# A change to a kernel

A Trainium2 kernel in raw Bass for eight cores. Each change is traced through the code before it is run; then its result is given, and at the end why.

## The inputs

From the reference program:

~~~python
kernel_name = 'mk_seq_postln_d2_jaxref_r8_e6acd0'
~~~

The reference program's inputs, by name, type and shape, before any split over the cores:

~~~text
L0_attn_x: float32 [16, 256, 256]
L0_attn_Wqkv: float32 [768, 256]
L0_attn_Wproj: float32 [256, 256]
L0_ffn_gate_w: float32 [704, 256]
L0_ffn_up_w: float32 [704, 256]
L0_ffn_down_w: float32 [256, 704]
L0_ffn_gate_s: float32 [704]
L0_ffn_up_s: float32 [704]
L0_ffn_down_s: float32 [256]
L1_attn_W_qkv: float32 [8192, 256]
L1_attn_W_z: float32 [4096, 256]
L1_attn_W_a: float32 [32, 256]
L1_attn_W_b: float32 [32, 256]
L1_attn_conv_w: float32 [8192, 1, 4]
L1_attn_A_log: float32 [32]
L1_attn_dt_bias: float32 [32]
L1_attn_norm_w: float32 [128]
L1_attn_W_out: float32 [256, 4096]
L1_ffn_gate_W_packed: int32 [2048, 128]
L1_ffn_gate_scales: float32 [2048, 8]
L1_ffn_up_W_packed: int32 [2048, 128]
L1_ffn_up_scales: float32 [2048, 8]
L1_ffn_down_W_packed: int32 [256, 1024]
L1_ffn_down_scales: float32 [256, 64]
~~~

## The kernel

This version passes the check below. Parts that the changes do not touch are left out, as marked.

~~~python
from contextlib import ExitStack
import concourse.bass as bass
from concourse import mybir
P = 128
F32 = mybir.dt.float32
F32R = mybir.dt.float32r
F16 = mybir.dt.float16
F8 = mybir.dt.float8e4
I32 = mybir.dt.int32
U8 = mybir.dt.uint8
SIGNS = 0x80808080 - (1 << 32)
ALU = mybir.AluOpType
# ... lines 13 to 16 left out
class Norm:
    def __init__(self, ctx, nc, name, tiles, groups=1, strided=False):
        def sb(what, shape):
            return ctx.enter_context(nc.sbuf_tensor(f"{name}_{what}", shape, F32))
# ... lines 21 to 53 left out
    def tensor(self, nc, pe, X, pair, ident, u, odd_even):
        step = self.groups * P if self.strided else P
        for k in range(self.tiles):
            pe.wait_ge(self.s_xn, u * self.tiles + k + 1)
            for kk in range(2):
                cols = slice(kk, 256, 2) if odd_even else slice(kk * P, kk * P + P)
# ... lines 60 to 71 left out
def softmax_attention(nc, c, X, XT, XH, XL, xT, w_qkv, w_proj, NB, constants, later, s_later, packed, values):
# ... lines 73 to 75 left out
    with ExitStack() as ctx:
        def sb(name, shape, dt=F32):
            return ctx.enter_context(nc.sbuf_tensor("sa_" + name, shape, dt))
        bank = ctx.enter_context(nc.psum_tensor("sa_banks", [P, 8, 512], F32))
# ... lines 80 to 86 left out
        S = sb("scores", [P, 4, 384])
# ... lines 88 to 93 left out
        norm = Norm(ctx, nc, "sa_norm", 2, groups=2)
# ... lines 95 to 176 left out
        def _(pe):
# ... lines 178 to 190 left out
            def score(n):
                b, ct, e, pair = heads(n)
# ... lines 193 to 225 left out
            def cross(n):
                b, ct, e, pair = heads(n)
# ... lines 228 to 247 left out
            def turn_sums(g):
# ... lines 249 to 251 left out
                else:
                    pe.wait_ge(s["v_kept"], 2)
# ... lines 254 to 283 left out
                norm.tensor(nc, pe, X, rows_turned(b), c["ident"], b, False)
# ... lines 285 to 292 left out
        def _(act):
            a = nc.scalar
            a.preload_act_table(ACT.Exp)
            def keep_q(b):
                act.wait_ge(s["q_done"], b + 1)
                for e in range(2):
                    a.activation(qz[:, b, :, e, :], bank[:, SUMS, :].rearrange("p (k t) -> p k t", k=2), ACT.Copy, scale=c["parity"][:, e:e + 1]).then_inc(s["q_kept"], 1)
            def keep_k(b):
                act.wait_ge(s["k_done"], b + 1)
                for e in range(2):
                    a.activation(kz[:, b, :, e, :], bank[:, ROWS, :].rearrange("p (k t) -> p k t", k=2), ACT.Identity,
                                 scale=row_of[:, e:e + 1], bias=minus_of[:, 1 - e:2 - e]).then_inc(s["k_kept"], 1)
            def keep_v(b, at):
# ... lines 306 to 308 left out
                a.activation(V[:, b, :, :, 0:16], bank[:, at, :].rearrange("p (k h d) -> p k h d", k=2, d=16), ACT.Copy).then_inc(s["v_kept"], 1)
# ... lines 310 to 319 left out
            def weigh(j):
                if j < UNITS:
# ... lines 322 to 325 left out
                    a.activation(ET[:, j % ETS, :, 0:384], bank[:, at:at + 2, 0:384], ACT.Exp, scale=-1.0).then_inc(s["exps"], 1)
                if j % 2 and 3 <= j <= UNITS + 1:
# ... lines 328 to 331 left out
                    a.activation(OT[:, g % 2, :], bank[:, SUMS, 0:256], ACT.Copy).then_inc(s["sums_kept"], 1)
            def out_turn(b):
# ... lines 334 to 336 left out
                a.activation(aoT[:, :, :], bank[:, banks("out_turn", b)[0], :].rearrange("p (k t) -> p k t", k=2), ACT.Copy).then_inc(s["aoT"], 1)
# ... lines 338 to 345 left out
        def _(dve):
            v = nc.vector
            def score(n):
                b, ct, e, pair = heads(n)
# ... lines 350 to 364 left out
            def weigh(j):
                if j % 2 and 5 <= j <= UNITS + 3:
# ... lines 367 to 374 left out
                    v.tensor_tensor(ao[:, :, :].rearrange("p t (c j e d) -> p c e t j d", c=2, j=4, e=2)[:, ct, e, :, :, :], rows[:, :, :, 0:16],
                                    rsum[:, g % 2, :, :].unsqueeze(3).to_broadcast([P, 2, 4, 16]), ALU.mult).then_inc(s["ao"], 1)
# ... lines 377 to 379 left out
            def out_project(b):
# ... lines 381 to 386 left out
                norm.vector_stats(nc, dve, X, b)
                norm.vector_var(nc, dve, b)
            def turn_rows(b):
                norm.vector_rows(nc, dve, X, b)
            def low_rows(b):
                norm.vector_low(nc, dve, rows_turned(b), XH, XL, b)
            def nothing(i):
                pass
# ... lines 395 to 400 stand in the diff
            v.tensor_copy(c["ident16"][:, :], c["ident"][:, :])
            dve.wait_ge(s["k_done"], 1)
            dve.wait_ge(s["parities"], 1)
            for e in range(2):
                v.tensor_scalar(kz[:, 0, :, e, :], bank[:, ROWS, :].rearrange("p (k t) -> p k t", k=2), row_of[:, e:e + 1], minus_of[:, 1 - e:2 - e],
                                ALU.mult, ALU.add).then_inc(s["k_kept"], 1)
            dve.wait_ge(s["cleared"], 2)
            steps(score, turn, weigh, nothing, out_project, turn_rows, low_rows)
def gated_ffn(nc, name, c, X, XT, XH, XL, wgu, wd, scaled_by, sizes, func, gate_scale, up_scale, down_scale, odd_even, out, s_stored, ahead=None, ready=None):
# ... lines 410 to 413 left out
    with ExitStack() as ctx:
        def sb(what, shape, dt=F32):
            return ctx.enter_context(nc.sbuf_tensor(f"{name}_{what}", shape, dt))
        bank = ctx.enter_context(nc.psum_tensor(name + "_banks", [P, 8, 512], F32))
# ... lines 418 to 422 left out
        norm = Norm(ctx, nc, name + "_norm", 4)
# ... lines 424 to 454 left out
        def _(pool):
            g = nc.gpsimd
            for i in range(IT):
# ... lines 458 to 461 left out
                else:
# ... lines 463 to 471 left out
                    g.tensor_tensor(dnw[:, i % 2, :], dn, scales[:, 2, i // 2 * 256:i // 2 * 256 + 256], ALU.mult).then_inc(s["w_scaled"], 1)
# ... lines 473 to 478 left out
        def _(sp):
            if out is not None:
                for k in range(2):
                    sp.wait_ge(norm.s_xn, 2 * k + 2)
# ... lines 483 to 522 left out
                norm.tensor(nc, pe, X, tail_banks, c["ident"], 0, odd_even)
        @block.scalar
        def _(act):
            a = nc.scalar
            def split(i):
# ... lines 528 to 535 left out
                a.activation(dH[0:m, i % RING, :], dn, ACT.Copy).then_inc(s["w_high"], 1)
            def high(i):
# ... lines 538 to 541 left out
                a.activation(hH[0:m, i % HRING, :], h[0:m, i % 2, :], ACT.Copy).then_inc(s["h_high"], 1)
            for i in range(2):
                split(i)
            for i, m in enumerate(sizes):
# ... lines 546 to 548 left out
                scale = whole_scale if gate_scale is None else gate_scale[0:m, i:i + 1]
                a.activation(gact[0:m, i % 2, :], bank[0:m, i % 2, :], func, scale=scale).then_inc(s["gate_kept"], 1)
# ... lines 551 to 560 left out
        def _(dve):
# ... lines 562 to 585 left out
            for half in range(2):
                dve.wait_ge(s["down_half"], half + 1)
                tiles = slice(2 * half, 2 * half + 2)
                src, rows = bank[:, 4 + 2 * half:6 + 2 * half, 0:256], X[:, tiles, :]
                if down_scale is not None:
                    v.tensor_tensor(scaled[:, tiles, :], src, down_scale[:, :].unsqueeze(1).to_broadcast([P, 2, 256]), ALU.mult).then_inc(s["scaled"], 1)
                    dve.wait_ge(s["scaled"], half + 1)
                    src = scaled[:, tiles, :]
                    v.tensor_tensor(rows, src, rows, ALU.add).then_inc(s["res"], 1)
                else:
                    v.scalar_tensor_tensor(rows, src, whole_scale, rows, ALU.mult, ALU.add).then_inc(s["res"], 1)
# ... lines 597 to 639 left out
K, Q, V0, V1 = range(4)
LEVELS = 7
TURNS = LEVELS - 1
class Decays:
    def __init__(self, ctx, nc, c, XT, w_ab, ab_rows, bank, spare, nbeta, NT, scratch):
        self.nc, self.c, self.XT, self.bank, self.nbeta, self.NT = nc, c, XT, bank, nbeta, NT
        self.tmp = spare[:, 0, 0:4 * NT * 32].rearrange("p (k t h) -> p k t h", k=4, t=NT)
        self.cols = spare[:, 1, 0:NT * 32]
# ... lines 648 to 653 left out
    def sync_store(self, sp):
        sp.wait_ge(self.s["kept"], 1)
        for tt in range(self.NT):
            sp.dma_start(self.scratch[tt // 2, :, tt % 2, :], self.turned[tt * 32:tt * 32 + 32, :]).then_inc(self.s_scratch, 16)
# ... lines 658 to 673 left out
    def tensor_turn(self, pe):
        self.nc.tensor.transpose(self.bank[:, 3, 0:P], self.cols, self.c["ident"][:, :]).then_inc(self.s["turned"], 1)
    def scalar_row(self, act):
        self.nc.scalar.activation(self.row[:, 2, :], self.row[:, 1, :], ACT.Exp).then_inc(self.s["scalar"], 1)
    def scalar_exp(self, act):
# ... lines 679 to 683 left out
        a.activation(ex, ex, ACT.Exp, scale=-1.0).then_inc(s["scalar"], 1)
        a.activation(self.tmp[:, 3, :, :], self.ab[:, :, 32:64], ACT.Exp, scale=-1.0).then_inc(s["scalar"], 1)
    def scalar_log(self, act):
        act.wait_ge(self.s["scalar"], 3)
        self.nc.scalar.activation(self.tmp[:, 2, :, :], self.tmp[:, 1, :, :], ACT.Ln, bias=self.c["one"][:, 0:1]).then_inc(self.s["scalar"], 1)
    def scalar_decays(self, act):
        act.wait_ge(self.s["vector"], 3)
        self.nc.scalar.activation(self.cols.rearrange("p (t h) -> p t h", t=self.NT), self.tmp[:, 1, :, :], ACT.Exp, scale=-1.0).then_inc(self.s["scalar"], 1)
    def scalar_rows(self, act):
        act.wait_ge(self.s["turned"], 1)
        self.nc.scalar.activation(self.turned[:, :], self.bank[:, 3, 0:P], ACT.Copy).then_inc(self.s["kept"], 1)
# ... lines 695 to 698 left out
    def vector_logs(self, dve):
# ... lines 700 to 703 left out
        v.tensor_tensor(tmp[:, 1, :, :], tmp[:, 0, :, :], self.row[:, 2, :].unsqueeze(1).to_broadcast([P, self.NT, 32]), ALU.mult).then_inc(s["vector"], 1)
    def vector_beta(self, dve):
        v, s, tmp = self.nc.vector, self.s, self.tmp
        dve.wait_ge(s["scalar"], 4)
        v.tensor_scalar(tmp[:, 3, :, :], tmp[:, 3, :, :], -1.0, -1.0, ALU.mult, ALU.add).then_inc(s["vector"], 1)
        dve.wait_ge(s["vector"], 4)
        v.reciprocal(self.nbeta[:, :, :], tmp[:, 3, :, :]).then_inc(s["vector"], 1)
def linear_attention(nc, c, X, XT, XH, XL, scratch, w_in, w_out, taps, first_loads, MP2, moves, NH, NP, next_weights):
    N = NH
    NT = 4 * NP
    COPIES = 96
    with ExitStack() as ctx:
        def sb(name, shape, dt=F32):
            return ctx.enter_context(nc.sbuf_tensor(name, shape, dt))
        def sem(name):
            return ctx.enter_context(nc.semaphore(name))
        bank = ctx.enter_context(nc.psum_tensor("delta_banks", [P, 8, 512], F32))
        nbeta = sb("neg_beta_all", [P, NT, 32])
        w, wH, wL, cw, w_ab, ab_rows = first_loads
        wz = sb("w_z_head", [P, 2, 256])
        wzH, wzL = sb("w_z_high", [P, 2, 256], F32R), sb("w_z_low", [P, 2, 256], F32R)
        wo = sb("w_out_head", [P, 2, 256])
        woH, woL = sb("w_out_high", [P, 2, 256], F32R), sb("w_out_low", [P, 2, 256], F32R)
        cv = sb("conv_out", [P, 4, 512])
# ... lines 728 to 735 stand in the diff
        D = sb("decay", [P, 4, 384])
        M16 = sb("m16", [P, 2, 512], F16)
        Y16 = sb("y16", [P, LEVELS, 2, 512], F16)
        X16 = sb("x16", [P, 2, 512], F16)
        T16 = sb("t16", [P, 2, 512], F16)
        pair = sb("pair_columns", [P, P], F16)
        TR = sb("t_last", [P, 2, 512], F32R)
        VT2 = sb("v_rows", [P, 2, 2, 512])
        VR2 = sb("v_rounded", [P, 2, 512], F32R)
# ... lines 745 to 755 left out
        y = sb("y_rows", [P, 2, 512])
        yT = XT
        yH, yL = sb("y_cols_high", [P, 2, 512], F32R), sb("y_cols_low", [P, 2, 512], F32R)
        decays = Decays(ctx, nc, c, XT, w_ab, ab_rows, bank, sq, nbeta, NT, scratch)
# ... lines 760 to 766 stand in the diff
        s = {k: sem("s_" + k) for k in names}
        block = ctx.enter_context(nc.Block())
        YB, XB, WB, PB = 0, (1, 2), 3, (4, 5, 6, 7)
        blocks = [slice(k * P, k * P + P) for k in range(4)]
        def rows_bank(h, half):
            return XB[half] if h == N - 1 else WB
        def turned_banks(t):
            k = (PB[K], YB)[t]
# ... lines 775 to 779 left out
        def keys_bank(m, b, part):
            return (YB, WB)[part] if m == 0 and b else PB[K + part]
        def sums_bank(which):
            return bank[:, PB[which], 0:4 * COPIES].rearrange("p (t n) -> p t n", t=4)
        narrow = [slice(k * 64, k * 64 + 64) for k in range(4)]
# ... lines 785 to 806 left out
        def _(sp):
            for i in range(NH + 3):
# ... lines 809 to 822 left out
                if 0 < i < NH:
                    if i >= 2:
                        sp.wait_ge(s["scanned"], i * 4)
                    sp.dma_start(aspread[:, :, :].rearrange("p (b j) n -> p b (j n)", b=2),
                                 scratch[0][:, 2 * i:2 * i + 2, :, :].rearrange("b j t n -> b (j t n)").unsqueeze(0).to_broadcast([P, 2, 512])).then_inc(s["spread"], 16)
# ... lines 828 to 839 left out
        def _(pool):
            g = nc.gpsimd
            def seeds(m):
                if m:
# ... lines 844 to 851 stand in the diff
                                          ALU.is_equal, 0.0, base=0, channel_multiplier=-1)
                ins.then_inc(s["seeded"], 1)
            def kqv_low(m):
                pool.wait_ge(s["kqv_high"], m)
# ... lines 856 to 859 left out
            def square(m, which):
                pool.wait_ge(s["silu_done"], m * 4 + K + which + 1)
                if m:
# ... lines 863 to 877 stand in the diff
            def y_low(o):
                pool.wait_ge(s["y_high"], o + 1)
                g.tensor_tensor(yL[:, :, :], yT[:, :, :], yH[:, :, :], ALU.subtract).then_inc(s["y_low"], 1)
            def gain_pow(o):
                pool.wait_ge(s["gain_in"], o + 1)
                g.tensor_tensor(ogp[:, :], og[:, :], c["mhalf"][:, 0:8], ALU.pow).then_inc(s["gain_pow"], 1)
            def gain_pow_last(t):
                pool.wait_ge(s["gain_in"], N + t)
                cols = slice(4 * t, 4 * t + 4)
                g.tensor_tensor(ogp[:, cols], og[:, cols], c["mhalf"][:, 0:4], ALU.pow).then_inc(s["gain_pow"], 1)
            def next_scaled(i):
# ... lines 889 to 892 left out
                by = scales[:, 0:2, i * P:i * P + P].unsqueeze(2).to_broadcast([P, 2, 2, P])
                g.tensor_tensor(next_whole(i), codes[:, :, :, i * P:i * P + P], by, ALU.mult).then_inc(s["next_scaled"], 1)
            def scale_rows(o):
                pool.wait_ge(s["gain_done"], o + 1)
                pool.wait_ge(s["y_raw"], o * 2 + 2)
                for t in range(2):
                    rows_t = y[:, t, :].rearrange("p (k d) -> p k d", k=4)
                    g.tensor_tensor(rows_t, rows_t, gain[:, 4 * t:4 * t + 4].unsqueeze(2).to_broadcast([P, 4, P]), ALU.mult).then_inc(s["y_scaled"], 1)
            def minus_i(n):
                for half in range(2):
                    blk = MP2[:, n % 3, :, 0, half * 256:half * 256 + P]
                    ins = g.affine_select(blk, blk, [[0, 4], [1, P]], ALU.not_equal, -1.0, base=0, channel_multiplier=-1)
                ins.then_inc(s["minus_i"], 1)
            def m16(m):
                pool.wait_ge(s["mp_done"], m * 4 + 3)
                if m:
                    pool.wait_ge(s["y_ready"], m * LEVELS)
                for k in range(2):
                    g.affine_select(M16[:, k, :].rearrange("p (k t) -> p k t", k=4), MP2[:, m % 3, :, 0, k * 256:k * 256 + P], [[0, 4], [1, P]],
                                    ALU.not_equal, 1.0, base=0, channel_multiplier=-1).then_inc(s["m16_done"], 1)
            def front():
                g.memset(pair[:, :], 1.0).then_inc(s["pair"], 1)
                pool.wait_ge(s["pair"], 1)
# ... lines 916 to 944 stand in the diff
                scale_rows(before)
                wo_low(before)
                gain_pow_last(0)
# ... lines 948 to 951 left out
                for u in range(2):
                    after.gpsimd_rstd(nc, pool, c["mhalf"], u)
            steps(front, step, drain)
        @block.scalar
        def _(act):
            a = nc.scalar
            def scale_out(m, ct):
# ... lines 959 to 961 left out
                if m and ct in (K, Q):
                    act.wait_ge(s["kk_done"], m * 2)
                a.activation(cv[:, ct, :], bank[:, PB[ct], :], ACT.Copy, scale=cw[:, m % 2, ct, 3:4]).then_inc(s["conv_scaled"], 1)
            def kqv_high(m):
                act.wait_ge(s["kqv_loaded"], m * 16)
                act.wait_ge(s["proj"], m * 4)
                a.activation(wH[:, :, :], w[:, :, :], ACT.Copy).then_inc(s["kqv_high"], 1)
            def z_high(m):
# ... lines 970 to 972 left out
                a.activation(wzH[:, :, :], wz[:, :, :], ACT.Copy).then_inc(s["z_high"], 1)
            def wo_high(o):
# ... lines 975 to 977 left out
                a.activation(woH[:, :, :], wo[:, :, :], ACT.Copy).then_inc(s["out_high"], 1)
            def y_high(o):
# ... lines 980 to 982 left out
                a.activation(yH[:, :, :], yT[:, :, :], ACT.Copy).then_inc(s["y_high"], 1)
            def y_high_last(t):
                act.wait_ge(s["yT_kept"], (N - 1) * 2 + t + 1)
                act.wait_ge(s["out_done"], (N - 1) * 2)
                a.activation(of_half(yH, t), of_half(yT, t), ACT.Copy).then_inc(s["y_high"], 1)
            def next_high(i):
                act.wait_ge(s["next_scaled"], i + 1)
                a.activation(wH[:, i, :], w[:, i, :], ACT.Copy).then_inc(s["next_high"], 1)
            def silu(m, ct):
                act.wait_ge(s["conv_done"], m * 4 + ct + 1)
                a.activation(cv[:, ct, :], cv[:, ct, :], ACT.Silu).then_inc(s["silu_done"], 1)
            def norm_of(m, which):
                act.wait_ge(s["ss_done"], m * 2 + which + 1)
                a.activation(norm[:, 4 * which:4 * which + 4], sums_bank(which)[:, :, 0], ACT.Identity, bias=c["eps6"][:, 0:1]).then_inc(s["norm_done"], 1)
            def keep_v(m, half):
# ... lines 998 to 1006 stand in the diff
                    act.wait_ge(s["yT_kept"], (h - 1) * 2)
                a.activation(zs[:, h % 2, j, :], bank[:, 6 + j, :], ACT.Silu).then_inc(s["zs_done"], 1)
            def keep_o(h, t):
# ... lines 1010 to 1015 left out
                if b == WB:
                    a.activation(y[:, t, :], bank[:, b, :], ACT.Copy)
# ... lines 1018 to 1020 left out
            def keep_first(h, again):
                name = "w0b" if again else "w0a"
                act.wait_ge(s[name], h + 1)
                a.activation(W0[:, :], bank[:, WB, :], ACT.Copy).then_inc(s[name + "_kept"], 1)
            def round_v(h):
                act.wait_ge(s["v2_kept"], h + 1)
                a.activation(VR1[:, :], VT2[:, h % 2, 1, :], ACT.Copy).then_inc(s["v2_rounded"], 1)
# ... lines 1028 to 1034 left out
            def keep_x(n, lv):
# ... lines 1036 to 1038 left out
                a.activation(halves(flat(X16), lv, 0), packed(bank[:, XB[0], :], lv), ACT.Copy).then_inc(s["x_kept"], 1)
            def keep_t(n, lv):
                act.wait_ge(s["xt_ready"], n * TURNS + lv)
                a.activation(halves(flat(T16), lv, 1), packed(bank[:, XB[1], :], lv), ACT.Copy).then_inc(s["t_kept"], 1)
# ... lines 1043 to 1120 left out
        def _(dve):
            v = nc.vector
            def conv(m, ct, lag):
                raw = bank[:, PB[ct], :].rearrange("p (s t) -> p s t", s=2)
                acc = cv[:, ct, :].rearrange("p (s t) -> p s t", s=2)
# ... lines 1126 to 1129 left out
                v.scalar_tensor_tensor(acc[:, :, lag:256], raw[:, :, 0:256 - lag], cw[:, m % 2, ct, 3 - lag:4 - lag],
                                       acc[:, :, lag:256], ALU.mult, ALU.add).then_inc(s["conv_done" if lag == 3 else "conv_step"], 1)
            def scan(m, k):
                if k == 0:
                    if m:
                        dve.wait_ge(s["spread"], m * 16)
                    else:
                        dve.wait_ge(decays.s["cast"], 1)
                    dve.wait_ge(s["seeded"], m + 1)
# ... lines 1139 to 1147 stand in the diff
                    dve.wait_ge(s["scanned"], m * 4 + 4)
                    if m >= 3:
                        dve.wait_ge(s["o_done"], (m - 2) * 2)
                for part in range(2):
                    v.tensor_tensor(MP2[:, m % 3, 2 * b:2 * b + 2, part, :], bank[:, keys_bank(m, b, part), 0:384].unsqueeze(1).to_broadcast([P, 2, 384]),
                                    D[:, 2 * b:2 * b + 2, :], ALU.mult).then_inc(s["mp_done"], 1)
            def factors(h):
                return fq[:, h % 2, :, :, :].rearrange("p t b j -> p (t b j)")
            def gain_input(h):
                dve.wait_ge(s["y_raw"], h * 2 + 2)
                v.tensor_tensor(og[:, :], oss[:, :], f2[:, h % 2, :], ALU.mult).then_inc(s["gain_step"], 1)
                dve.wait_ge(s["gain_step"], h + 1)
                v.tensor_scalar(og[:, :], og[:, :], 1.0 / 128, 1e-6, ALU.mult, ALU.add).then_inc(s["gain_in"], 1)
            def gain_input_last(t):
                h, cols = N - 1, slice(4 * t, 4 * t + 4)
                dve.wait_ge(s["y_raw"], h * 2 + t + 1)
                v.tensor_tensor(og[:, cols], oss[:, cols], f2[:, h % 2, cols], ALU.mult).then_inc(s["gain_step"], 1)
                dve.wait_ge(s["gain_step"], N + t)
                v.tensor_scalar(og[:, cols], og[:, cols], 1.0 / 128, 1e-6, ALU.mult, ALU.add).then_inc(s["gain_in"], 1)
            def gain_of_last(t):
                cols = slice(4 * t, 4 * t + 4)
                dve.wait_ge(s["gain_pow"], N + t)
                v.tensor_tensor(gain[:, cols], ogp[:, cols], factors(N - 1)[:, cols], ALU.mult).then_inc(s["gain_done"], 1)
            def gain_of(h):
# ... lines 1172 to 1181 stand in the diff
                dve.wait_ge(s["q_step"], h + 1)
                v.tensor_tensor(f2[:, h % 2, :], factors(h), factors(h), ALU.mult).then_inc(s["q_fac"], 1)
            def scale_last(t):
                dve.wait_ge(s["gain_done"], N + t)
# ... lines 1186 to 1188 left out
                v.tensor_tensor(by_k[0], by_k[1], gain[:, 4 * t:4 * t + 4].unsqueeze(2).to_broadcast([P, 4, P]), ALU.mult).then_inc(s["y_scaled"], 1)
            def gated_last(t):
# ... lines 1191 to 1194 left out
                v.scalar_tensor_tensor(of_half(yT, t), turned_banks(t), c["norm_w"][:, 0:1], of_half(zs[:, h % 2, :, :], t), ALU.mult, ALU.mult).then_inc(s["yT_kept"], 1)
# ... lines 1196 to 1208 left out
            def gated(h, j):
# ... lines 1210 to 1213 left out
                v.scalar_tensor_tensor(yT[:, j, :], bank[:, 6 + j, :], c["norm_w"][:, 0:1], zs[:, h % 2, j, :], ALU.mult, ALU.mult).then_inc(s["yT_kept"], 1)
# ... lines 1215 to 1218 left out
            def mask(n, lv):
                dve.wait_ge(s["y_ready"], n * LEVELS + lv + 1)
                if n == 0 and lv == 3:
                    dve.wait_ge(s["filled"], 1)
                v.tensor_tensor(Y16[:, lv, :, :].rearrange("p g (b two s) -> p g b two s", two=2, s=1 << lv)[:, :, :, 0, :],
                                bank[:, YB, :].rearrange("p (g b s) -> p g b s", g=2, s=1 << lv),
                                packed(c["level"][:, lv, :], lv).unsqueeze(1).to_broadcast([P, 2, 256 >> lv, 1 << lv]), ALU.mult).then_inc(s["y_masked"], 1)
            def first_t(n):
                dve.wait_ge(s["m16_done"], n * 2 + 2)
                if n:
                    dve.wait_ge(s["xt_ready"], n * TURNS)
                v.tensor_tensor(T16[:, :, :].rearrange("p g (k t) -> p (g k) t", k=4), M16[:, :, :].rearrange("p g (k t) -> p (g k) t", k=4),
                                pair[:, :].unsqueeze(1).to_broadcast([P, 8, P]), ALU.mult).then_inc(s["t_first"], 1)
            def residual(h, half):
                dve.wait_ge(s["r2" if half else "r1"], h + 1)
                if half:
                    dve.wait_ge(s["v2_kept"], h + 1)
                v.tensor_tensor(RR[:, :], bank[:, WB, :], VT2[:, h % 2, half, :], ALU.add).then_inc(s["r2_kept" if half else "r1_kept"], 1)
            def solved(h, half):
                dve.wait_ge(s["c2" if half else "c1"], h + 1)
                v.tensor_tensor(W[:, half, :], bank[:, WB, :], W0[:, :], ALU.add).then_inc(s["w2_kept" if half else "w1_kept"], 1)
            def carried(h):
                dve.wait_ge(s["v2"], h + 1)
                rows = VT2[:, h % 2, 1, :]
                v.tensor_tensor(rows, bank[:, WB, :], rows, ALU.add).then_inc(s["v2_kept"], 1)
            def front():
                v.memset(seed[:, :, P:2 * P], 0.0)
                identities(v, 0, 3)
                conv(0, K, 1)
                conv(0, K, 2)
                decays.vector_inputs(dve)
                conv(0, K, 3)
                decays.vector_logs(dve)
                decays.vector_beta(dve)
                for lag in (1, 2, 3):
# ... lines 1254 to 1260 stand in the diff
                    conv(0, V0, lag)
                matrices(0, 0)
                matrices(0, 1)
                for lag in (1, 2, 3):
                    conv(0, V1, lag)
            def step(n):
# ... lines 1267 to 1271 left out
                ahead(conv, K, 1)
                ahead(conv, K, 2)
                ahead(conv, K, 3)
                ahead(conv, Q, 1)
                solving(residual, 0)
                ahead(conv, Q, 2)
                output(gain_of)
                ahead(conv, Q, 3)
# ... lines 1280 to 1287 left out
                now(mask, 3)
                ahead(conv, V1, 2)
                ahead(conv, V1, 3)
                ahead(scan, 0)
# ... lines 1292 to 1298 stand in the diff
                ahead(scan, 2)
                now(mask, 5)
                ahead(scan, 3)
                ahead(matrices, 0)
# ... lines 1303 to 1346 left out
        def _(pe):
            t = nc.tensor
            def project(m, ct):
                if ct == K and m:
                    pe.wait_ge(s["kqv_low"], m)
                if ct in (K, Q) and m:
                    pe.wait_ge(s["mp_done"], m * 4)
                elif m:
                    pe.wait_ge(s["v_kept"], m * 2 - (1 if ct == V0 else 0))
                for kk in range(2):
                    for k, (a, b) in enumerate(((wH, XH), (wH, XL), (wL, XH))):
                        ins = t.matmul(bank[:, PB[ct], :], a[:, kk, ct * P:ct * P + P], b[:, kk, :], start=kk == 0 and k == 0, stop=kk == 1 and k == 2)
                ins.then_inc(s["proj"], 1)
            def sums(m, which):
                pe.wait_ge(s["sq_done"], m * 2 + which + 1)
                pe.wait_ge(s["conv_done"], m * 4 + K + which + 1)
# ... lines 1363 to 1374 stand in the diff
                    pe.wait_ge(s["added"], (m - 3) * 2 + half + 1)
                for k in range(4):
                    b, j = k // 2, k % 2
                    last = t.transpose(bank[:, 6 + half, blocks[k]], cv[:, V0 + j, b * 256 + half * P:b * 256 + half * P + P], c["ident"][:, :])
# ... lines 1379 to 1385 stand in the diff
                    pe.wait_ge(s["mp_done"], m * 4 + 2)
# ... lines 1387 to 1396 stand in the diff
                pe.wait_ge(s["zs_done"], (h + 1) * 2 + j + 1 if h + 1 < N else N * 2)
                for b in range(2):
                    for tt in range(2):
                        o = (2 * b + tt) * P
                        ins = t.transpose(bank[:, 6 + j, o:o + P], y[:, tt, blocks[2 * b + j]], c["ident"][:, :])
                ins.then_inc(s["y_turned"], 1)
            def out_tile(b, tt, to):
                o, n = (2 * b + tt) * P, 0
                for j in range(2):
                    for rows, w_rows in ((yH, woH), (yH, woL), (yL, woH)):
                        last = t.matmul(to, rows[:, j, o:o + P], w_rows[:, j, :], start=n == 0, stop=n == 5)
                        n += 1
                return last
            def out_product(h, b, tiles=(0, 1)):
# ... lines 1411 to 1413 left out
                for tt in tiles:
# ... lines 1415 to 1417 left out
            def out_product_last(tt):
                pe.wait_ge(s["out_low"], N)
                pe.wait_ge(s["y_low"], N + tt)
# ... lines 1421 to 1424 left out
            def y_turn_last(tt):
                pe.wait_ge(s["y_scaled"], (N - 1) * 2 + tt + 1)
                pe.wait_ge(s["mp_done"], N * 4)
# ... lines 1428 to 1431 left out
            def gate(h, j):
# ... lines 1433 to 1436 left out
                else:
                    pe.wait_ge(s["v_kept"], N * 2)
# ... lines 1439 to 1443 left out
            def level_left(n, lv):
                if lv == 0:
                    pe.wait_ge(s["m16_done"], n * 2 + 2)
# ... lines 1447 to 1472 left out
            def front():
                project(0, K)
                decays.tensor_project(pe)
                project(0, Q)
                decays.tensor_cast(pe)
                decays.tensor_turn(pe)
                project(0, V0)
# ... lines 1480 to 1486 stand in the diff
                for k in range(4):
                    last = t.matmul(bank[:, to, blocks[k]], lhs(k), rhs[:, blocks[k]], start=True, stop=True)
                last.then_inc(s[done], 1)
            def inverse(half):
                return lambda k: TR[:, half, blocks[k]]
            def matrix(h, part, at):
                return lambda k: MP2[:, h % 3, k, part, at * P:at * P + P]
            def first(h, half):
                if half == 0:
                    pe.wait_ge(s["v_kept"], h * 2 + 2)
# ... lines 1497 to 1499 left out
                    products(h, inverse(0), VR2[:, h % 2, :], "w0a")
# ... lines 1501 to 1503 left out
            def residual(h, half):
                pe.wait_ge(s["w0b_kept" if half else "w0a_kept"], h + 1)
                pe.wait_ge(s["minus_i"], h + 1)
                products(h, matrix(h, 0, 2 * half), W0, "r2" if half else "r1")
            def correction(h, half):
                pe.wait_ge(s["r2_kept" if half else "r1_kept"], h + 1)
# ... lines 1510 to 1513 left out
            def rows_out(h, half):
                to = rows_bank(h, half)
                if half == 0:
                    pe.wait_ge(s["w2_kept" if to == WB else "w1_kept"], h + 1)
# ... lines 1518 to 1527 left out
            def step(n):
# ... lines 1529 to 1547 left out
                solving(first, 1)
                now(level_left, 3)
                solving(gate, 0)
                now(level_right, 3)
# ... lines 1552 to 1558 stand in the diff
                output(y_turn, 1)
                solving(rows_out, 0)
                now(level_left, 5)
                ahead(keys, 0)
# ... lines 1563 to 1571 left out
            def drain():
# ... lines 1573 to 1593 left out
                for u in range(2):
                    after.tensor(nc, pe, X, after_banks[u], c["ident"], u, True)
            steps(front, step, drain)
def program(nc, a, out, NB=16, NH=16):
    NT = 2 * NB
    with ExitStack() as ctx:
        def sb(name, shape, dt=F32):
            return ctx.enter_context(nc.sbuf_tensor(name, shape, dt))
        X = sb("X", [P, NT, 256])
        XT = sb("XT", [P, 2, NT * P])
# ... lines 1604 to 1610 stand in the diff
        s_later = ctx.enter_context(nc.semaphore("s_later"))
        def const(k):
            return c[k][tuple(slice(None) for _ in c[k].shape)], a[k]
        w_kqv, taps = sb("w_kqv_head", [P, 2, 512]), sb("taps_head", [P, 2, 4, 4])
# ... lines 1615 to 1617 left out
        with ExitStack() as own:
# ... lines 1619 to 1623 left out
            later += [const(k) for k in ("level", "norm_w")]
            later += [(w_kqv[:, :, :], a["w_in"][0][:, :, 0:512]), (taps[:, 0, :, :], a["taps"][0]), (w_ab[:, :, :], a["w_ab"]),
                      (ab_rows[:, 0:2, :], a["rows"].to_broadcast([P, 2, 32]))]
# ... lines 1627 to 1645 left out
def _layout(i):
# ... lines 1647 to 1658 left out
    def cols(s):
# ... lines 1660 to 1667 left out
    cq, ck, cv = cw[:2048].reshape(16, 1, 128, 4), cw[2048:4096].reshape(16, 1, 128, 4), cw[4096:].reshape(16, 2, 128, 4)
# ... lines 1669 to 1683 left out
    after = np.where(r[None] > r[:, None], np.float32(1e30), np.float32(0))
# ... lines 1685 to 1701 left out
~~~

## The check

Each version is built for the chip and then run in the instruction-level simulator with its race detector on. The run must end, and the outputs must be finite and agree with the reference within bounds. A version can fail by a data race, a semaphore race, a deadlock, NaN or inf, wrong values, a read of memory that it has not written, or a refusal by the build. The simulator fills memory that was never written with NaN and refuses most reads of bytes that still belong to an earlier tile. The race detector takes semaphore waits and drains, with what follows from them, as order. Queue order serves between TensorE's matmuls and transposes, except in the row-tile case below; on another engine it does not order a compute instruction's write after an earlier compute instruction's read, whatever the distance. It also counts as data races, when nothing orders them, two engines on one PSUM bank and 32-partition quadrant, reads included; two matmuls from different row tiles of one tiling mode into one bank and quadrant; and two Pool instructions in which different Q7 cores both read or both write the same 16 partitions, the cores being counted from each operand's start partition. A wait on an engine's compute instruction covers its earlier compute instructions. Most reads of SBUF or PSUM bytes last written under another tensor's name are refused, padding included.

## Change 1, to the kernel above

~~~diff
--- before.py
+++ after.py
@@ -395,6 +395,8 @@
             v.memset(c["one"][:, :], 1.0)
             v.memset(c["eps6"][:, :], 1e-6)
             v.memset(c["mhalf"][:, :], -0.5)
+            v.memset(c["half"][:, :], 0.5)
+            v.memset(c["minus1"][:, :], -1.0)
             dve.wait_ge(s["constants"], 16 * len(constants))
             v.tensor_scalar(row_of[:, :], c["parity"][:, :], -4.0, None, ALU.mult)
             v.tensor_scalar(minus_of[:, :], c["parity"][:, :], 4.0, None, ALU.mult).then_inc(s["parities"], 1)
@@ -728,8 +730,8 @@
         zs = sb("silu_z", [P, 2, 2, 512])
         sq = sb("qk_squares", [P, 2, 512])
         norm = sb("qk_norm", [P, 8])
-        rr = sb("qk_rnorm", [P, 8])
-        kn = sb("k_unit", [P, 512])
+        rr = sb("q_rnorm", [P, 4])
+        k_len, k_inv = sb("k_length", [P, 4]), sb("k_inverse_square", [P, 4])
         aspread = sb("decays_spread", [P, 4, 256])
         nbs = sb("neg_beta_cols", [P, 2, 4])
         seed = sb("decay_seeds", [P, 4, 384])
@@ -760,7 +762,7 @@
         after = Norm(ctx, nc, "out_norm", 2, groups=2, strided=True)
         after_banks = [bank[:, 2:4, :], bank[:, 4:6, :]]
         names = ("next_scaled next_high kqv_loaded taps_loaded0 taps_loaded1 z_loaded out_loaded out_high out_low y_high y_low kqv_high kqv_low z_high z_low cols proj conv_scaled conv_step conv_done silu_done "
-                 "pair spread scanned sq_done ss_done norm_done rnorm rk_cast k_unit filled v_turned v_kept kk_done mp_done m16_done "
+                 "pair spread scanned sq_done ss_done norm_done rnorm k_len k_inv filled v_turned v_kept kk_done mp_done m16_done "
                  "seeded minus_i z_done zs_done y_ready y_masked t_first xt_ready x_kept t_kept w0a w0a_kept r1 r1_kept c1 "
                  "w1_kept v2 v2_kept v2_rounded w0b w0b_kept r2 r2_kept c2 w2_kept o_done y_raw o_sq y_scaled gain_step gain_in gain_pow "
                  "gain_done y_turned yT_kept out_done added q_step q_fac").split()
@@ -844,8 +846,11 @@
                     pool.wait_ge(s["scanned"], m * 4)
                 else:
                     pool.wait_ge(decays.s["vector"], 5)
-                g.tensor_copy(nbs[:, :, :].rearrange("p t (b j) -> p t b j", b=2),
-                              nbeta[:, :, m * 2:m * 2 + 2].rearrange("p (b t) j -> p t b j", t=2)).then_inc(s["cols"], 1)
+                pool.wait_ge(s["norm_done"], m * 2 + 1)
+                g.tensor_tensor(k_inv[:, :], norm[:, 0:4], c["minus1"][:, :], ALU.pow).then_inc(s["k_inv"], 1)
+                pool.wait_ge(s["k_inv"], m + 1)
+                g.tensor_tensor(nbs[:, :, :].rearrange("p t (b j) -> p t b j", b=2), nbeta[:, :, m * 2:m * 2 + 2].rearrange("p (b t) j -> p t b j", t=2),
+                                k_inv[:, :].rearrange("p (b t) -> p t b", t=2).unsqueeze(3).to_broadcast([P, 2, 2, 2]), ALU.mult).then_inc(s["cols"], 1)
                 pool.wait_ge(s["cols"], m + 1)
                 for t in range(2):
                     ins = g.affine_select(seed[:, :, t * 256:t * 256 + P], nbs[:, t, :].unsqueeze(2).to_broadcast([P, 4, P]), [[0, 4], [1, P]],
@@ -863,15 +868,20 @@
                     pool.wait_ge(s["ss_done"], m * 2)
                 elif which == 0:
                     pool.wait_ge(decays.s["scalar"], 6)
+                    pool.wait_ge(decays.s["vector"], 5)
                 else:
                     pool.wait_ge(decays.s["turned"], 1)
                 g.tensor_tensor(sq[:, which, :], cv[:, K + which, :], cv[:, K + which, :], ALU.mult).then_inc(s["sq_done"], 1)
-            def rnorm(m, which):
-                pool.wait_ge(s["norm_done"], m * 2 + which + 1)
+            def rnorm(m):
+                pool.wait_ge(s["norm_done"], m * 2 + 2)
                 if m:
                     pool.wait_ge(s["q_fac"], m)
-                o = 4 * which
-                g.tensor_tensor(rr[:, o:o + 4], norm[:, o:o + 4], c["mhalf"][:, 0:4], ALU.pow).then_inc(s["rnorm"], 1)
+                g.tensor_tensor(rr[:, :], norm[:, 4:8], c["mhalf"][:, 0:4], ALU.pow).then_inc(s["rnorm"], 1)
+            def k_length(m):
+                pool.wait_ge(s["norm_done"], m * 2 + 1)
+                if m:
+                    pool.wait_ge(s["v_kept"], m * 2)
+                g.tensor_tensor(k_len[:, :], norm[:, 0:4], c["half"][:, :], ALU.pow).then_inc(s["k_len"], 1)
             def wo_low(o):
                 pool.wait_ge(s["out_high"], o + 1)
                 g.tensor_tensor(woL[:, :, :], wo[:, :, :], woH[:, :, :], ALU.subtract).then_inc(s["out_low"], 1)
@@ -916,29 +926,29 @@
                 g.affine_select(pair[:, :].rearrange("p (b two) -> p b two", two=2), pair[:, :].rearrange("p (b two) -> p b two", two=2), [[-2, 64], [0, 2]],
                                 ALU.is_ge, 0.0, base=0, channel_multiplier=1)
                 identities(g, 3, 5)
-                seeds(0)
                 square(0, 0)
                 square(0, 1)
-                rnorm(0, 0)
+                seeds(0)
+                rnorm(0)
                 identities(g, 5, LEVELS).then_inc(s["filled"], 1)
-                rnorm(0, 1)
+                k_length(0)
                 m16(0)
                 kqv_low(1)
             def step(n):
                 later, ahead, now, solving, output = heads_at(n)
                 output(gain_pow)
-                ahead(seeds)
                 ahead(square, 0)
                 now(minus_i)
                 ahead(square, 1)
                 output(scale_rows)
-                ahead(rnorm, 0)
+                ahead(seeds)
                 later(kqv_low)
                 output(wo_low)
                 output(y_low)
+                ahead(k_length)
                 ahead(m16)
                 now(z_low)
-                ahead(rnorm, 1)
+                ahead(rnorm)
             def drain():
                 before, last = N - 2, N - 1
                 gain_pow(before)
@@ -998,9 +1008,12 @@
                 act.wait_ge(s["v_turned"], m * 2 + half + 1)
                 if m >= 2:
                     act.wait_ge(s["r2_kept" if half else "r1_kept"], m - 1)
-                if half == 0:
-                    a.activation(VR2[:, m % 2, :], bank[:, 6, :], ACT.Copy)
-                a.activation(VT2[:, m % 2, half, :], bank[:, 6 + half, :], ACT.Copy).then_inc(s["v_kept"], 1)
+                act.wait_ge(s["k_len"], m + 1)
+                for out in (VR2[:, m % 2, :], VT2[:, m % 2, 0, :]) if half == 0 else (VT2[:, m % 2, 1, :],):
+                    for b in range(2):
+                        cols, tile = slice(b * 256, b * 256 + 256), 2 * b + half
+                        last = a.activation(out[:, cols], bank[:, 6 + half, cols], ACT.Copy, scale=k_len[:, tile:tile + 1])
+                last.then_inc(s["v_kept"], 1)
             def gate(h, j):
                 act.wait_ge(s["z_done"], h * 2 + j + 1)
                 if h >= 2:
@@ -1139,9 +1152,6 @@
                 by = aspread if m else decays.first
                 v.tensor_tensor_scan(D[:, k, 0:256], by[:, k, :], seed[:, k, 0:256], 0.0, ALU.mult, ALU.add)
                 v.tensor_tensor_scan(D[:, k, 256:384], by[:, k, P:256], seed[:, k, 256:384], 0.0, ALU.mult, ALU.add).then_inc(s["scanned"], 1)
-            def unit_k(m):
-                dve.wait_ge(s["rk_cast"], m + 1)
-                v.tensor_tensor(kn[:, :], bank[:, PB[K], :], cv[:, K, :], ALU.mult).then_inc(s["k_unit"], 1)
             def matrices(m, b):
                 dve.wait_ge(s["kk_done"], m * 2 + b + 1)
                 if b == 0:
@@ -1172,10 +1182,10 @@
                 dve.wait_ge(s["gain_pow"], h + 1)
                 v.tensor_tensor(gain[:, :], ogp[:, :], factors(h), ALU.mult).then_inc(s["gain_done"], 1)
             def q_factor(h):
-                dve.wait_ge(s["rnorm"], h * 2 + 2)
+                dve.wait_ge(s["rnorm"], h + 1)
                 if h >= 2:
                     dve.wait_ge(s["gain_done"], h - 1)
-                q = rr[:, 4:8].rearrange("p (b t) -> p t b", b=2)
+                q = rr[:, :].rearrange("p (b t) -> p t b", b=2)
                 for j in range(2):
                     ins = v.tensor_scalar(fq[:, h % 2, :, :, j], q, -(128.0 ** -0.5), None, ALU.mult)
                 ins.then_inc(s["q_step"], 1)
@@ -1254,7 +1264,6 @@
                     conv(0, Q, lag)
                 scan(0, 0)
                 scan(0, 1)
-                unit_k(0)
                 scan(0, 2)
                 scan(0, 3)
                 for lag in (1, 2, 3):
@@ -1292,7 +1301,6 @@
                 solving(residual, 1)
                 now(mask, 4)
                 ahead(scan, 1)
-                ahead(unit_k)
                 solving(solved, 1)
                 output(gated, 0)
                 output(gated, 1)
@@ -1363,12 +1371,6 @@
                 for tt in range(4):
                     last = t.matmul(sums_bank(which)[:, tt, :], sq[:, which, tt * P:tt * P + P], c["one"][:, 0:1].to_broadcast([P, COPIES]), start=True, stop=True)
                 last.then_inc(s["ss_done"], 1)
-            def rk_cast(m):
-                pe.wait_ge(s["rnorm"], m * 2 + 1)
-                pe.wait_ge(s["norm_done"], m * 2 + 1)
-                for tt in range(4):
-                    last = t.transpose(bank[:, PB[K], tt * P:tt * P + P], rr[:, tt:tt + 1].to_broadcast([P, P]), c["ident"][:, :])
-                last.then_inc(s["rk_cast"], 1)
             def turn_v(m, half):
                 pe.wait_ge(s["silu_done"], m * 4 + V1 + 1)
                 if m >= 3:
@@ -1379,7 +1381,6 @@
                 last.then_inc(s["v_turned"], 1)
             def keys(m, b):
                 if b == 0:
-                    pe.wait_ge(s["k_unit"], m + 1)
                     pe.wait_ge(s["norm_done"], m * 2 + 2)
                     pe.wait_ge(s["silu_done"], m * 4 + Q + 1)
                 elif m:
@@ -1387,10 +1388,11 @@
                 else:
                     pe.wait_ge(decays.s["kept"], 1)
                 o = b * 256
-                for r, rhs in ((0, kn[:, :]), (1, cv[:, Q, :])):
+                k = cv[:, K, :]
+                for r, rhs in ((0, k[:, :]), (1, cv[:, Q, :])):
                     to = keys_bank(m, b, r)
-                    t.matmul(bank[:, to, 0:256], kn[:, o:o + P], rhs[:, o:o + 256], start=True, stop=True)
-                    last = t.matmul(bank[:, to, 256:384], kn[:, o + P:o + 256], rhs[:, o + P:o + 256], start=True, stop=True)
+                    t.matmul(bank[:, to, 0:256], k[:, o:o + P], rhs[:, o:o + 256], start=True, stop=True)
+                    last = t.matmul(bank[:, to, 256:384], k[:, o + P:o + 256], rhs[:, o + P:o + 256], start=True, stop=True)
                 last.then_inc(s["kk_done"], 1)
             def y_turn(h, j):
                 pe.wait_ge(s["y_scaled"], h * 2 + 2)
@@ -1480,7 +1482,6 @@
                 project(0, V1)
                 for b in range(2):
                     sums(0, b)
-                rk_cast(0)
                 for b in range(2):
                     keys(0, b)
             def products(h, lhs, rhs, done, to=WB):
@@ -1552,7 +1553,6 @@
                 solving(residual, 1)
                 now(level_left, 4)
                 solving(gate, 1)
-                ahead(rk_cast)
                 solving(correction, 1)
                 output(y_turn, 0)
                 now(level_right, 4)
@@ -1604,7 +1604,7 @@
         XH, XL = sb("XT_high", [P, 2, NT * P], F32R), sb("XT_low", [P, 2, NT * P], F32R)
         c = {k: sb("c_" + k, shape) for k, shape in
              (("ident", [P, P]), ("level", [P, 7, 256]), ("causal", [P, 384]),
-              ("parity", [P, 2]), ("norm_w", [P, 1]), ("one", [P, 1]), ("eps6", [P, 1]), ("mhalf", [P, 8]))}
+              ("parity", [P, 2]), ("norm_w", [P, 1]), ("one", [P, 1]), ("eps6", [P, 1]), ("mhalf", [P, 8]), ("half", [P, 4]), ("minus1", [P, 4]))}
         c["ident16"] = sb("ident16", [P, P], F16)
         s_out = ctx.enter_context(nc.semaphore("s_out"))
         scratch = (nc.dram_tensor("decay_scratch", (NT // 2, 32, 2, P), F32, kind="Internal").ap(), ctx.enter_context(nc.semaphore("s_scratch")))
~~~

### Trace

1. The hunks in order.
- Softmax DVE setup: memsets of `c["half"]` (0.5) and `c["minus1"]` (-1).
- Buffers: `rr` shrinks to [P,4], `kn` goes, `k_len` and `k_inv` [P,4] come.
- Names: `rk_cast` and `k_unit` become `k_len` and `k_inv`.
- `seeds`: new wait on `norm_done`, a pow into `k_inv`, and `nbs` = `nbeta` * `k_inv`.
- `square`: an extra wait on decays `vector` 5. `rnorm` covers only q, and `k_length` is added.
- Pool front and step are reordered.
- `keep_v`: scaled copies, two per output, and a wait on `k_len`.
- `unit_k` and `rk_cast` are removed with their calls. `q_factor` counts `rnorm` by 1.
- `keys`: what was `kn` now comes from `cv[:, K, :]`, and the `k_unit` wait goes.
- Two new constants are allocated.

2. Is the algebra the same? The seed diagonal is per partition, so D[s,t] = -beta_s * decay. With raw k and beta_s/|k_s|^2, entry (s,t) of part 0 is the old entry times |k_t|/|k_s|. The recursion W'_t = v'_t + sum(entry * W'_s) is met by W' = |k_t| W_t when v' = |k_t| v_t. Part 1 gives beta_s/|k_s|^2 * (k_s.q_t) * |k_s| W_s, which is the old term. Both powers use the same `norm` (sum + eps), so eps also matches. `minus_i` and `m16` still force the diagonal. The algebra is equivalent.

3. Indices. `norm` column tt is token tile tt = 2b+t. `k_inv` as "(b t) -> t b", broadcast over j, gives [P,2,2,2], matching `nbs` and `nbeta` (NT=4). In `keep_v`, columns b*256..+256 are blocks 2b and 2b+1, which `turn_v` fills from b*256+half*P, hence tile 2b+half. For half=1, b=1 the scale column is 3. Correct. `rr[:, :]` now holds what `rr[:, 4:8]` held.

4. Legality. The Pool operands are all SBUF, with at most three free dims. `ACT.Copy` with a [P,1] scale already appears in `scale_out`. The float32r output `VR2` was already written by a Copy. `half` and `minus1` are memset on DVE beside `mhalf`, ahead of the later block. SBUF shrinks, since `kn` frees 2 KiB per partition.

5. `k_inv` hazards. The pow increments `k_inv`, and `pool.wait_ge(s["k_inv"], m + 1)` precedes the read. The next head's pow overwrites it after `pool.wait_ge(s["cols"], m + 1)` has covered the read. `nbs` is rewritten after `scanned` m*4, and the scans waited on `seeded` m. Closed.

6. `k_len` hazards. `k_length(m)` waits `v_kept` 2m, so head m-1's copies are done, and `keep_v(m)` waits `k_len` m+1. For m=1 the write waits for `v_kept` 2. In `keep_v`, only the last of four (half 0) or two (half 1) copies increments, and a wait on it covers the earlier ones. Closed.

7. Is `norm[:, 0:4]` overwritten while Pool reads it? `norm_of(m+1,0)` waits `ss_done` 2m+3, whose `sums` waits `sq_done` 2m+3. That square follows `seeds(m)`, `k_length(m)` and `rnorm(m)` on Pool, in the front for m=0 and in the previous step otherwise. A wait on a compute instruction covers earlier compute instructions of the engine. Closed.

8. `sq` shares bytes with the decays' `tmp` and `cols`. `vector_beta` reads `tmp[:, 3]` until decays `vector` 5. The old order had `seeds(0)` wait for that first, and the new wait in `square(0,0)` restores it. `square(0,1)` still waits `turned`.

9. `rr`: `rnorm(m)` waits `q_fac` m, after `q_factor(m-1)` has read it. `q_factor(h)` waits h+1. Closed.

10. `keys` now reads `cv[:, K, :]` directly. Readiness: `silu_done` 4m+Q+1 covers K's silu. Overwrite: `scale_out(m)` waits `kk_done` 2m for K and Q, so both `keys` of head m-1 are finished. Bank 4 was read by `norm_of`, covered by `norm_done` 2m+2.

11. What did the lost `k_unit` wait also cover? For head 0 it put `scan(0,0)` and `scan(0,1)` before `keys(0,1)`, which writes banks 0 and 3. If `decays.first` lay in bank 0, PE would now collide with DVE. Its definition is left out. `project(0, V0)` and `project(0, V1)` write banks 6 and 7 with no wait, banks 4 and 5 hold K and Q, and bank 3 holds the turn. The 1024 floats fit banks 0-1 or 1-2, and the odd choice `(YB, WB)` suggests that 1 and 2 were occupied. Earlier DVE reads, such as `vector_inputs`, precede conv Q and so are covered by `silu_done`. No fault is shown.

12. Front deadlock? `scan(0,0)` needs `seeded` 1, then `norm_done` 1, `sums(0,0)`, `sq_done` 1, and conv K and Q. All of these are before the scans on DVE. The old `unit_k(0)` needed the same `norm_done` before conv V0, so ACT cannot have placed it behind silu V0. `k_length(0)` follows `rnorm(0)`, which needs `norm_done` 2. `keys(0,0)` needs that too, and the V turns come after it on PE.

13. Step deadlock, first part. `seeds(m)` sits where `rnorm(m,0)` was, with the same `norm_done` 2m+1, and `scanned` 4m is from the previous step. `sums(m,0)` cannot be in the PE stretch from `first 1` to the old `rk_cast`, so it is earlier. `scan 0` therefore gets its seeds without waiting on later DVE work.

14. Step deadlock, second part. `k_length(m)` is behind `y_low(o)`, which needs ACT's `y_high(o)`. Could ACT have `keep_v(m)` before `y_high(o)`? With m=n+1 and o=n-2, `turn_v(m, half)` waits `added` (m-3)*2+half+1, which is head o's output. That output needs `y_low(o)`, so `keep_v` already had to follow `y_high(o)` and `kqv_high` on ACT. At n=0 and 1 the static order is presumably the same. No cycle.

15. Accuracy. M16 now carries the ratio |k_t|/|k_s| in fp16. Over 128 dims the ratio should be moderate, so fp16 range holds, and the residual product remains in f32.

16. Weighing. The riskiest new access is `keys` reading `cv[:, K, :]`, closed by `act.wait_ge(s["kk_done"], m * 2)`. The remaining doubt is the location of `decays.first` and the unseen ACT order. The forecast is a pass.

Verdict before the run: it passes the check (chance of passing: 86 in 100).

### Result

The version passed the check. It also gave the right result on a Trainium2 chip.

## Why change 1 passed

A near version failed with a data race:

~~~text
RaceCondition: Single-core race (core 0)
WRITE(qk_squares) without proper synchronization with prior op READ(qk_squares) which is DVE instruction #231, but this WRITE is only synchronized with DVE instructions through #229.
Prior Instruction I-3811 : DVE Reciprocal wait:S[s_ab_vector]>=4 out=[dt.float32@neg_beta_all_set:[[128, 128], [1, 128]]] in=[dt.float32@qk_squares_set+384:[[1024, 128], [1, 128]]]  update:S[s_ab_vector]++1
Current Instruction I-1411 :  PL TensorTensor wait:S[s_ab_scalar]>=6 out=[dt.float32@qk_squares_set:[[1024, 128], [1, 512]]] in=[dt.float32@conv_out_set:[[2048, 128], [1, 512]], dt.float32@conv_out_set:[[2048, 128], [1, 512]]] op=AluOpType.mult  update:S[s_sq_done]++1
~~~

From that version to this one:

~~~diff
--- before.py
+++ after.py
@@ -869,4 +869,5 @@
                 elif which == 0:
                     pool.wait_ge(decays.s["scalar"], 6)
+                    pool.wait_ge(decays.s["vector"], 5)
                 else:
                     pool.wait_ge(decays.s["turned"], 1)
~~~

The easiest place to break is the reordered Pool front. `sq` doubles as the decays' scratch: `self.tmp = spare[:, 0, 0:4 * NT * 32]` with NT = 4 is 512 floats, and `tmp[:, 3]` starts at float 384. `vector_beta` ends with a reciprocal that reads it and raises decays `vector` to 5. `square(0, 0)` writes all 512 floats.

Before the change `seeds(0)` stood ahead of the squares on Pool and its `pool.wait_ge(decays.s["vector"], 5)` covered that read. Now the squares come first, because `seeds` needs `norm_done`. The near version had only the `silu_done` 1 and `scalar` 6 waits there. Its message names exactly this pair: READ by DVE #231, the Reciprocal at `qk_squares_set+384`, and the Pool multiply over 512 floats, synchronized only through #229. The added wait in `square` orders the write after the reciprocal.

The deciding rule is the checker's: only semaphore waits and drains order accesses across engines. The Trainium skill agrees that engines synchronize only through semaphores.

Elsewhere the rescaling cancels. Part 0 gains |k_t|/|k_s|, V gains |k_t|, and part 1 gains 1/|k_s|, which cancels W's |k_s|. `keys` reads `cv[:, K, :]` after `silu_done` 4m+2, and `scale_out` waits `kk_done` 2m before overwriting it.

The trace in hindsight. The forecast was right. Step 8 decided it: it found the shared bytes, the old cover by `seeds(0)` and the wait on `vector` 5 that replaces it, although the summary ranked `keys` as the riskiest access. Step 11 guessed where `decays.first` lies, step 14 said "presumably" about the ACT order at n = 0 and 1 and relied on the left-out `added` increments, and step 15 assumed a moderate key ratio. The simulator pass shows that neither of the first two hid a fault the checker sees, though it does not show where `decays.first` lies; the correct chip result supports the accuracy for these inputs.

To carry over. When work on one engine is reordered, list the waits in the block that moves later, and check whether instructions now ahead of it reuse scratch bytes that those waits protected.
